# A change to a kernel

A Trainium2 kernel in Tile for eight cores. Each change is traced through the code before it is run; then its result is given, and at the end why.

## The inputs

From the reference program:

~~~python
kernel_name = 'mk_conv_preact_d2_conv_nhwc256_f69d02'
~~~

The reference program's inputs, by name, type and shape, before any split over the cores:

~~~text
x: bfloat16 [8, 64, 64, 256]
L0_conv_dw_w: bfloat16 [3, 3, 1, 256]
L0_conv_dw_b: bfloat16 [256]
L0_conv_om_w: bfloat16 [256, 864]
L0_conv_om_b: bfloat16 [864]
L0_conv_vp_w: bfloat16 [256, 256]
L0_conv_vp_b: bfloat16 [256]
L0_conv_op_w: bfloat16 [256, 256]
L1_conv_kernel: bfloat16 [3, 3, 256, 256]
L1_conv_bias: bfloat16 [256]
~~~

## The kernel

This version passes the check below. Parts that the changes do not touch are left out, as marked.

~~~python
from contextlib import ExitStack
import numpy as np
import concourse.bass as bass
import concourse.tile as tile
from concourse import mybir
from concourse.replica_groups import get_cc_xor_peer_info
BF = mybir.dt.bfloat16
F32 = mybir.dt.float32
U16 = mybir.dt.uint16
I32 = mybir.dt.int32
ALU = mybir.AluOpType
AF = mybir.ActivationFunctionType
AX = mybir.AxisListType
PSUM = bass.MemoryType.PSUM
def input_shard_spec():
    return {"x": (("core_a", "core_b", "hbm"), None, None, None)}
def _consts():
    ident = np.eye(128, dtype=np.float32)
    sh = np.zeros((128, 5, 64), np.float32)
    for i in range(2):
        for a in range(5):
            for p in range(64):
                q = p + a - 2
                if 0 <= q < 64:
                    sh[64 * i + p, a, q] = 1.0
    g8 = np.kron(np.eye(16, dtype=np.float32), np.ones((8, 8), np.float32))
    X = sum(np.eye(64, k=k, dtype=np.float32) for k in (-1, 0, 1))
    m0 = np.block([[X, X], [X, X]])
    z = np.zeros((64, 64), np.float32)
    mm = np.block([[z, z], [X, z]])
    mp = np.block([[z, X], [z, z]])
    e0 = np.zeros((128, 128), np.float32)
    e0[0, :] = 1.0
    e0[64, :] = 1.0
    cb = np.concatenate([ident, sh.reshape(128, 320), -sh.reshape(128, 320), e0], axis=1)
    cf = np.concatenate([g8, m0, mm, mp], axis=1)
    return cb.astype(np.float32), cf.astype(np.float32)
def _win(ap, dims, part=None):
    return bass.AP(tensor=ap.tensor, offset=ap.offset, ap=[part or list(ap.ap[0])] + [list(d) for d in dims])
def kernel(tc, ins, outs):
    nc = tc.nc
    out = outs[0]
    x = ins["x"][:, :, :, :].rearrange("n h w c -> (n h w) c").rearrange("(t p) c -> p t c", p=128)
    of = out[:, :, :, :].rearrange("n h w c -> n (h w) c")
    cb_np, cf_np = _consts()
    cb_d = nc.inline_tensor(cb_np, name="cb_tab")
    cf_d = nc.inline_tensor(cf_np, name="cf_tab")
    PE, ACT, DVE, POOL, SP = (
        mybir.EngineType.PE, mybir.EngineType.Activation, mybir.EngineType.DVE, mybir.EngineType.Pool, mybir.EngineType.SP,
    )
    with ExitStack() as top:
        P = lambda name, bufs=1, **kw: top.enter_context(tc.tile_pool(name=name, bufs=bufs, **kw))
        cpool = P("const")
        late = P("late")
        big = late.tile([128, 8, 2048], BF, name="big")
        xT = big[:].bitcast(F32).rearrange("p g (k n) -> p g k n", k=2)
        sums = late.tile([128, 2, 2, 8], F32, name="sums")
        viol = late.tile([128, 8, 3], F32, name="viol")
        neg1 = late.tile([128, 1], F32, name="neg1")
        nc.vector.memset(neg1[:], -1.0)
        warm = late.tile([128, 1], F32, name="warm")
        nc.scalar.activation(out=warm[:], in_=neg1[:], func=AF.Sqrt, scale=-1.0)
        cb = cpool.tile([128, 896], BF, name="cb")
        cf = cpool.tile([128, 512], F32, name="cf")
        ident = cb[:, 0:128]
        sh = cb[:, 128:448].rearrange("p (a q) -> p a q", a=5)
        shn = cb[:, 448:768].rearrange("p (a q) -> p a q", a=5)
        e0 = cb[:, 768:896]
        g8 = cf[:, 0:128]
        bm = [cf[:, 128:256], cf[:, 256:384], cf[:, 384:512]]
        ones = cpool.tile([128, 128], BF, name="ones")
        opw = cpool.tile([128, 2, 256], BF, name="opw")
        kb = cpool.tile([128, 9, 2, 256], BF, name="kb")
        alphab = cpool.tile([128, 256], F32, name="alphab")
        biasc = cpool.tile([128, 2], F32, name="biasc")
        with ExitStack() as l0:
            LP = lambda name, bufs=1, **kw: l0.enter_context(tc.tile_pool(name=name, bufs=bufs, **kw))
            per = LP("per")
            V = per.tile([128, 36, 256], BF, name="V")
            omw = per.tile([128, 4, 2, 27, 16], BF, name="omw")
            ombr = per.tile([128, 2, 27, 16], BF, name="ombr")
            xnp = per.tile([128, 2, 66, 66], BF, name="xnp")
            vpw = per.tile([128, 2, 8, 32], BF, name="vpw")
            vpbb = per.tile([128, 8, 32], BF, name="vpbb")
            diag = per.tile([128, 2, 9, 64], BF, name="diag")
            dwb = per.tile([128, 4], F32, name="dwb")
            with ExitStack() as pro:
                PP = lambda name, bufs=1, **kw: pro.enter_context(tc.tile_pool(name=name, bufs=bufs, **kw))
                pre = PP("pre")
                xR = pre.tile([128, 32, 256], BF, name="xR")
                omraw = pre.tile([128, 4, 864], BF, name="omraw")
                omb = pre.tile([128, 864], BF, name="omb")
                vpraw = pre.tile([128, 2, 256], BF, name="vpraw")
                rows = pre.tile([128, 256], BF, name="rows")
                vpb = pre.tile([128, 256], BF, name="vpb")
                dwc = pre.tile([128, 2, 11], F32, name="dwc")
                nc.gpsimd.dma_start(out=cb[:], in_=cb_d[:, :])
                nc.vector.memset(rows[:], 0.0)
                nc.sync.dma_start(out=rows[0:9, :], in_=ins["L0_conv_dw_w"][:, :, :, :].rearrange("a b o c -> (a b o) c"))
                nc.sync.dma_start(out=rows[9:10, :], in_=ins["L0_conv_dw_b"][:].rearrange("(o c) -> o c", o=1))
                nc.sync.dma_start(out=rows[10:11, :], in_=ins["L1_conv_bias"][:].rearrange("(o c) -> o c", o=1))
                for q in range(8):
                    nc.sync.dma_start(out=xR[:, 4 * q : 4 * q + 4, :], in_=x[:, 4 * q : 4 * q + 4, :])
                nc.vector.memset(omb[:], 0.0)
                nc.vector.memset(ones[:], 1.0)
# ... lines 106 to 126 left out
                with tc.tile_pool(name="ps0", bufs=1, space=PSUM) as ps0:
                    pR = ps0.tile([128, 2, 16], F32, name="pR")
                    for k in range(2):
                        nc.tensor.matmul(out=pR[:, k, 0:11], lhsT=rows[:, 128 * k : 128 * k + 128], rhs=ident[:, 0:11], start=True, stop=True)
                    pR2 = ps0.tile([128, 4], F32, name="pR2")
# ... lines 132 to 144 left out
                    bst = pre.tile([128, 2, 8, 6], F32, name="bst")
                    for q in range(8):
                        for k in range(2):
                            pt = ps0.tile([128, 512], BF, name="pt", bufs=4)
# ... lines 149 to 159 left out
                    mv1 = pre.tile([128, 2, 2], F32, name="mv1")
                    for k in range(2):
                        nc.vector.bn_aggr(out=mv1[:, k, :], in_=bst[:, k, :, :])
                    m21 = pre.tile([128, 2], F32, name="m21")
                    nc.vector.tensor_tensor(out=m21[:], in0=mv1[:, :, 0], in1=mv1[:, :, 0], op=ALU.mult)
                    nc.vector.tensor_tensor(out=mv1[:, :, 1], in0=mv1[:, :, 1], in1=m21[:], op=ALU.add)
                    rstd1 = pre.tile([128, 2], F32, name="rstd1")
                    nb1 = pre.tile([128, 2], F32, name="nb1")
                    pw = ps0.tile([128, 512], F32, name="pw")
                    for t in range(3):
                        nc.tensor.matmul(out=pw[:], lhsT=ident, rhs=big[:, 6:8, 768:1024], start=True, stop=True)
                    pg = ps0.tile([128, 4], F32, name="pg")
# ... lines 172 to 174 left out
                    mg = pre.tile([128, 2, 2], F32, name="mg")
# ... lines 176 to 199 left out
            def dw(r, k, pool, dst, off):
                pd = pool.tile([128, 2, 512], F32, name="po")
# ... lines 202 to 211 left out
                for i in range(2):
                    q = 2 * k + i
                    nc.scalar.activation(
                        out=dst[:, 2 * r : 2 * r + 2, off + 256 * q : off + 256 * q + 256], in_=pd[:, i, :].rearrange("p (g n) -> p g n", g=2),
                        func=AF.Identity, bias=dwb[:, q : q + 1], scale=1.0,
                    )
            with ExitStack() as mn:
                MP = lambda name, bufs=1, **kw: mn.enter_context(tc.tile_pool(name=name, bufs=bufs, reuse_waits="tile", **kw))
                w1 = MP("w1")
                w2 = MP("w2", 2)
                apool = MP("apool", 10)
                pso = MP("pso", 2, space=PSUM)
                psf = MP("psf", 1, space=PSUM)
                psm = MP("psm", 2, space=PSUM)
                mn.enter_context(tc.manual_schedule())
                st = [dict() for _ in range(9)]
                NP = lambda g, ax: (2, 2, 2, 1, 1)[ax] if g < 7 else 1
                def binarize():
                    pal = psm.tile([128, 256], F32, name="pm")
                    kf = kb[:].rearrange("p a b n -> p (a b) n")
                    for h in range(2):
                        T = w2.tile([128, 4, 4, 256], BF, name="Pt")
                        ka = _win(T[:, 0:1], [[256, 9], [1, 256]])
                        nc.vector.tensor_scalar(
                            out=ka.bitcast(U16), in0=kf[:, 9 * h : 9 * h + 9, :].bitcast(U16), scalar1=0x7FFF, scalar2=None, op0=ALU.bitwise_and
                        )
                        for t in range(9):
                            nc.tensor.matmul(
                                out=pal[:], lhsT=ones[:], rhs=_win(T[:, t // 4 : t // 4 + 1, t % 4, :], [[1, 256]]), start=(h + t == 0), stop=(h * 8 + t == 16)
                            )
                    nc.scalar.activation(out=alphab[:], in_=pal[:], func=AF.Copy, scale=4.0 / (2304.0 * 2304.0))
                def vrow(r):
                    pv = psm.tile([128, 2, 256], F32, name="pm")
                    hs, ps = ((1,), slice(64, 128)) if r < 0 else ((0,), slice(0, 64)) if r >= 32 else ((0, 1), slice(0, 128))
                    for d in range(2):
                        for k in range(2):
                            for h in hs:
                                nc.tensor.matmul(
                                    out=pv[64 * h : 64 * h + 64, d, :], lhsT=xnp[:, k, r + d + 1 + 32 * h, 1:65], rhs=vpw[:, k, :, :],
                                    start=(k == 0), stop=(k == 1), skip_group_check=True,
                                )
                    nc.vector.tensor_tensor(
                        out=V[ps, r + 2 : r + 4, :], in0=pv[ps, :, :],
                        in1=vpbb[ps].rearrange("p (o c) g -> p o (c g)", o=1).to_broadcast([ps.stop - ps.start, 2, 256]), op=ALU.add,
                    )
                def om(g, part):
                    D = st[g]
                    if part == 0:
                        D["M"] = w2.tile([128, 9, 4, 32], BF, name="Mm")
                        D["P"] = w2.tile([128, 18, 4, 32], BF, name="Pp")
                        D["N"] = w2.tile([128, 18, 4, 32], BF, name="Nn")
                        D["C"] = w2.tile([128, 9, 4, 32], BF, name="Cc")
                    u, gh = divmod(part, 2)
                    po = pso.tile([128, 2, 512], F32, name="po")
                    for q in range(5):
                        for j in range(2):
                            s = slice(64 * j, 64 * j + 64)
                            nc.tensor.matmul(
                                out=po[:, j, 0:432],
                                lhsT=big[s, g, 1024 + 256 * q + 128 * u : 1152 + 256 * q + 128 * u] if q < 4 else e0[s, :],
                                rhs=omw[s, q, gh, :, :] if q < 4 else ombr[s, gh, :, :], start=(q == 0), stop=(q == 4),
                            )
                    dst = lambda T: T[:].rearrange("p c (h u) g -> p h u c g", u=2)[:, :, u, :, 16 * gh : 16 * gh + 16]
                    src = lambda lo, hi: po[:, :, lo:hi].rearrange("p h (c g) -> p h c g", g=16)
                    nc.scalar.activation(out=dst(D["C"]), in_=src(0, 144), func=AF.Abs)
                    nc.scalar.activation(out=dst(D["N"]), in_=src(0, 288), func=AF.Relu, scale=-1.0)
                    if g == 0:
                        nc.vector.tensor_copy(out=dst(D["M"]), in_=src(288, 432))
                        nc.vector.tensor_scalar(out=dst(D["P"]), in0=src(0, 288), scalar1=0.0, scalar2=None, op0=ALU.max)
                    else:
                        nc.scalar.copy(out=dst(D["M"]), in_=src(288, 432))
                        nc.scalar.activation(out=dst(D["P"]), in_=src(0, 288), func=AF.Relu)
                fl = lambda T: T[:].rearrange("p c u g -> p (c u g)")
                def wp(g):
                    D = st[g]
                    Cy = fl(D["C"])
                    nc.vector.tensor_scalar(out=Cy, in0=Cy, scalar1=-1.0, scalar2=1.0, op0=ALU.mult, op1=ALU.add)
                    MY = w1.tile([128, 3, 9, 128], BF, name="MY")
                    for a, T in enumerate((fl(D["N"])[:, 0:1152], Cy, fl(D["P"])[:, 0:1152])):
                        nc.vector.tensor_tensor(out=MY[:, a, :, :].rearrange("p k n -> p (k n)"), in0=fl(D["M"]), in1=T, op=ALU.mult)
                    D["W"] = [MY]
                    for b, T in enumerate((D["N"], D["P"])):
                        W = w1.tile([128, 3, 9, 128], BF, name=f"W{b}")
                        nc.vector.tensor_tensor(
                            out=W[:].rearrange("p a k n -> p a (k n)"), in0=MY[:].rearrange("p a k n -> p a (k n)"),
                            in1=fl(T)[:, 1152:2304].rearrange("p (o n) -> p o n", o=1).to_broadcast([128, 3, 1152]), op=ALU.mult,
                        )
                        D["W"].append(W)
                def check(g, n):
                    D = st[g]
                    junk = w1.tile([128, 1152], BF, name="junk")
                    T = (fl(D["C"]), fl(D["N"])[:, 1152:2304], fl(D["P"])[:, 1152:2304])[n]
                    nc.scalar.activation(
                        out=junk[:], in_=T, func=AF.Relu, scale=1.0 if n else -1.0, bias=neg1[:, 0:1] if n else 0.0, accum_out=viol[:, g, n : n + 1]
                    )
                def ax_(g, ax):
                    D = st[g]
                    M1, Wn, Wp = D["W"]
                    pa = pso.tile([128, 2, 512], F32, name="po")
# ... lines 311 to 321 left out
                    A = apool.tile([128, 5, 2, 2, 32], BF, name="A")
# ... lines 323 to 327 left out
                def prod(g, ax, pool):
                    D = st[g]
# ... lines 330 to 334 left out
                    T = w2.tile([128, 2, 4, 256], BF, name="Pq") if pool else w2.tile([128, 4, 4, 256], BF, name="Pt")
# ... lines 336 to 342 left out
                def fin(g, ax, pool):
                    D = st[g]
                    if "pf" not in D:
                        D["pf"], D["n"] = psf.tile([128, 2, 512], F32, name="pf"), 0
# ... lines 347 to 356 left out
                def out0(g):
                    D = st[g]
                    D["oG"] = w1.tile([128, 4, 256], BF, name="oG")
                    nc.scalar.copy(out=D["oG"][:].rearrange("p u c -> p (u c)"), in_=D["pf"][:].rearrange("p h n -> p (h n)"))
                def out1(g):
                    D = st[g]
                    oG = D["oG"]
                    pt = psm.tile([128, 2, 4, 128], BF, name="pm")
                    for k in range(2):
                        for hu in range(4):
                            nc.tensor.transpose(out=pt[:, k, hu, :], in_=oG[:, hu, 128 * k : 128 * k + 128], identity=ident)
                    D["oT"] = w1.tile([128, 2, 512], BF, name="oT")
                    nc.scalar.copy(out=D["oT"][:].rearrange("p k n -> p (k n)"), in_=pt[:].rearrange("p k u n -> p (k u n)"))
                def out2(g):
                    D = st[g]
                    pxs = []
                    for co in range(2):
                        px = psm.tile([128, 512], F32, name="pm")
                        nc.tensor.matmul(out=px[:], lhsT=ident, rhs=big[:, g, 512 * co : 512 * co + 512], start=True, stop=False)
                        for k in range(2):
                            nc.tensor.matmul(out=px[:], lhsT=opw[:, k, 128 * co : 128 * co + 128], rhs=D["oT"][:, k, :], start=False, stop=(k == 1))
                        pxs.append(px)
                    for co in range(2):
                        nc.scalar.activation(out=xT[:, g, co, :], in_=pxs[co][:], func=AF.Copy, accum_out=sums[:, 0, co, g : g + 1])
                def sq(g):
                    for co in range(2):
                        junk = w1.tile([128, 1152], BF, name="junk")
                        nc.scalar.activation(out=junk[:, 0:512], in_=xT[:, g, co, :], func=AF.Square, accum_out=sums[:, 1, co, g : g + 1])
# ... lines 385 to 401 left out
                for g in range(8):
                    n1, n2 = g + 1 < 8, g + 2 < 8
                    for ax in range(5):
                        prod(g, ax, True)
                    if g == 0:
                        for ax in range(3):
                            prod(g, ax, False)
                    elif n1:
                        wp(g + 1)
                    seq = "o0 t d o1 o2 x p0 a0 f0 v0 o3 f1 a1 q c0 v1 p1 f2 a2 c1 p2 a3 c2 f3 p3 a4 p4 f4"
                    if g == 0:
                        seq = "m0 f0 m1 f1 p0 m2 f2 m3 p1 b w s d o0 p2 o1 a0 v0 o2 a1 c0 v1 a2 c1 o3 a3 c2 f3 p3 a4 p4 f4"
                    elif g == 7:
                        seq = "t f0 f1 p0 x q v0 f2 v1 p1 p2 f3 p3 p4 f4"
                    if g > 0:
                        out0(g - 1)
                        for ax in range(2):
                            prod(g, ax, False)
                    for it in seq.split():
                        n = int(it[1]) if len(it) > 1 else 0
                        if it[0] == "o" and n2:
                            om(g + 2, n)
                        elif it[0] == "m":
                            om(g + 1, n)
                        elif it[0] == "s":
                            nc.vector.tensor_scalar(out=kb[:], in0=kb[:], scalar1=0.0, scalar2=0.5, op0=ALU.is_gt, op1=ALU.subtract)
                        elif it[0] == "w":
                            wp(g + 1)
                        elif it[0] == "b":
                            binarize()
                        elif it[0] == "t" and g > 0:
                            out1(g - 1)
                        elif it[0] == "x" and g > 0:
                            out2(g - 1)
                        elif it[0] == "q" and g > 0:
                            sq(g - 1)
                        elif it[0] == "d" and g < 4:
                            dw(2 + g // 2, g % 2, pso, big, 1024)
                        elif it[0] == "p":
                            fin(g, n, True)
                        elif it[0] == "f":
                            fin(g, n, False)
                        elif it[0] == "a" and n1:
                            ax_(g + 1, n)
                        elif it[0] == "c" and n1:
                            check(g + 1, n)
                        elif it[0] == "v":
                            if n1:
                                vrow(4 * g + 6 + 2 * n)
                            for ax in ((2,), (3, 4))[n] if g else ((3,), (4,))[n]:
                                prod(g, ax, False)
                out0(7)
# ... lines 454 to 456 left out
            with ExitStack() as sl:
                SP_ = lambda name, bufs=1, **kw: sl.enter_context(tc.tile_pool(name=name, bufs=bufs, **kw))
                vt = SP_("vt")
                vp = SP_("vp", space=PSUM)
                vs = vt.tile([128, 1], F32, name="vs")
                vi = vt.tile([1, 1], I32, name="vi")
                nc.vector.tensor_reduce(out=vs[:], in_=viol[:].rearrange("p a b -> p (a b)"), axis=AX.X, op=ALU.add)
                pv_ = vp.tile([1, 1], F32, name="pv_")
                nc.tensor.matmul(out=pv_[:], lhsT=vs[:], rhs=neg1[:], start=True, stop=True)
                nc.vector.tensor_scalar(out=vi[:], in0=pv_[:], scalar1=0.0, scalar2=None, op0=ALU.is_lt)
                flag = nc.values_load(vi[0:1, 0:1], min_val=0, max_val=1)
                with tc.If(flag > 0, preferred_fallthrough_block=False):
                    _general(nc, tc, ins, x, dw, xnp, V, omw, ombr, e0, opw, ident, xT, sums)
        with ExitStack() as l1:
            LP = lambda name, bufs=1, **kw: l1.enter_context(tc.tile_pool(name=name, bufs=bufs, reuse_waits="tile", **kw))
            q1 = LP("q1")
            hp = q1.tile([128, 3, 2, 66, 64], BF, name="hp")
            ab = q1.tile([128, 2, 4096], BF, name="ab")
            xb = q1.tile([128, 2, 4096], BF, name="xb")
            Kc = q1.tile([128, 32], F32, name="Kc")
            recv = [q1.tile([128, 7, 4, 256], BF, name=f"recv{i}") for i in range(4)]
            nc.vector.memset(hp[:, :, :, 0:66:65, :], -0.5)
            nc.vector.memset(hp[:, 0, :, 1:65, 0:1], -0.5)
            nc.vector.memset(hp[:, 2, :, 1:65, 63:64], -0.5)
            st2 = q1.tile([128, 4], F32, name="st2")
            mean2 = q1.tile([128, 2], F32, name="mean2")
            nmean2 = q1.tile([128, 2], F32, name="nmean2")
            rstd2 = q1.tile([128, 2], F32, name="rstd2")
            ms2 = q1.tile([128, 2], F32, name="ms2")
            rs2 = q1.tile([128, 2, 2], BF, name="rs2")
            beta = q1.tile([128, 34], F32, name="beta")
            nc.vector.memset(beta[:], 0.0)
            ps2 = LP("ps2", 1, space=PSUM)
            q2 = LP("q2", 3)
            psc = LP("psc", 5, space=PSUM)
            psr = LP("psr", 2, space=PSUM)
            nc.vector.tensor_reduce(out=st2[:].rearrange("p (a b) -> p a b", a=2), in_=sums[:], axis=AX.X, op=ALU.add)
            psm2 = ps2.tile([128, 128], F32, name="psm2")
            pg2, pb, pk = psm2[:, 0:4], psm2[:, 32:96].rearrange("p (t n) -> p t n", n=2), psm2[:, 96:128]
            nc.tensor.matmul(out=pg2, lhsT=g8, rhs=st2[:], start=True, stop=True)
            nc.vector.tensor_scalar(out=mean2[:], in0=pg2[:, 0:2], scalar1=1.0 / 32768.0, scalar2=None, op0=ALU.mult)
            nc.vector.tensor_scalar(out=nmean2[:], in0=pg2[:, 0:2], scalar1=-1.0 / 32768.0, scalar2=None, op0=ALU.mult)
            nc.vector.tensor_scalar(out=ms2[:], in0=pg2[:, 2:4], scalar1=1.0 / 32768.0, scalar2=None, op0=ALU.mult)
            xv = lambda k, rc: xT[:, 4 * (rc % 2) : 4 * (rc % 2) + 4, k, 256 * (rc // 2) : 256 * (rc // 2) + 256]
            for rc in range(4):
                rr = slice(1 + 16 * rc, 17 + 16 * rc)
                for k in range(2):
                    nc.vector.tensor_scalar(
                        out=hp[:, 1, k, rr, :].rearrange("p (g y) x -> p g (y x)", y=4), in0=xv(k, rc),
                        scalar1=mean2[:, k : k + 1], scalar2=0.5, op0=ALU.is_gt, op1=ALU.subtract,
                    )
                nc.vector.tensor_copy(out=hp[:, 0, :, rr, 1:64], in_=hp[:, 1, :, rr, 0:63])
                nc.gpsimd.tensor_copy(out=hp[:, 2, :, rr, 0:63], in_=hp[:, 1, :, rr, 1:64])
                for k in range(2):
                    nc.scalar.activation(
                        out=ab[:, k, 1024 * rc : 1024 * rc + 1024].rearrange("p (g n) -> p g n", g=4), in_=xv(k, rc),
                        func=AF.Abs, bias=nmean2[:, k : k + 1],
                    )
            _rstd(nc, q1, mean2[:], ms2[:], rstd2, 1e-5, "b")
            nc.vector.tensor_copy(out=rs2[:, :, 0], in_=rstd2[:])
            nc.vector.tensor_tensor(out=rs2[:, :, 1], in0=rstd2[:], in1=rs2[:, :, 0], op=ALU.subtract)
            for t in range(32):
                for k in range(2):
                    nc.tensor.matmul(
                        out=pb[:, t, :], lhsT=ab[:, k, 128 * t : 128 * t + 128], rhs=rs2[:, k, :], start=(k == 0), stop=(k == 1), skip_group_check=True
                    )
            nc.vector.tensor_reduce(out=beta[:, 1:33], in_=pb, axis=AX.X, op=ALU.add)
            for n, o in ((0, 1), (1, 0), (2, 2)):
                nc.tensor.matmul(out=pk, lhsT=bm[n], rhs=beta[:, o : o + 32], start=(n == 0), stop=(n == 2))
            nc.vector.tensor_copy(out=Kc[:], in_=pk)
            groups = [list(range(8))]
            cc = None
            for pc_i in range(8):
                Y = q2.tile([128, 4, 256], BF, name="Y")
                for k in range(2):
                    o, h = 2 * (pc_i % 4), 256 * (pc_i // 4)
                    nc.vector.tensor_scalar(
                        out=xb[:, k, 512 * pc_i : 512 * pc_i + 512].rearrange("p (g n) -> p g n", g=2), in0=xT[:, o : o + 2, k, h : h + 256],
                        scalar1=biasc[:, k : k + 1], scalar2=None, op0=ALU.add,
                    )
                for tt in range(0, 4, 2):
                    t0 = 4 * pc_i + tt
                    pc = psc.tile([128, 2, 256], F32, name="pc")
                    for d in range(2):
                        n = 0
                        for ky in range(3):
                            for kx in range(3):
                                for k in range(2):
                                    y0 = 2 * (t0 + d) + ky
                                    nc.tensor.matmul(
                                        out=pc[:, d, :], lhsT=hp[:, kx, k, y0 : y0 + 2, :], rhs=kb[:, 3 * ky + kx, k, :],
                                        start=(n == 0), stop=(n == 17), skip_group_check=True,
                                    )
                                    n += 1
                    pr = psr.tile([128, 2, 256], BF, name="pr")
                    for d in range(2):
                        for k in range(2):
                            c0 = 128 * (t0 + d)
                            nc.tensor.transpose(out=pr[:, d, 128 * k : 128 * k + 128], in_=xb[:, k, c0 : c0 + 128], identity=ident)
                    tmp = q2.tile([128, 2, 256], F32, name="tmp")
                    for d in range(2):
                        nc.vector.scalar_tensor_tensor(
                            out=tmp[:, d, :], in0=pc[:, d, :], scalar=Kc[:, t0 + d : t0 + d + 1], in1=alphab[:], op0=ALU.mult, op1=ALU.mult
                        )
                    nc.vector.tensor_tensor(out=Y[:, tt : tt + 2, :], in0=tmp[:], in1=pr[:], op=ALU.add)
                if pc_i % 4 == 0:
                    if cc is not None:
                        ctx.__exit__(None, None, None)
                    ctx = tc.collective(replica_groups=groups, shared_outs=[r[:] for r in recv], sems=4, stream="ab"[pc_i // 4])
                    cc = ctx.__enter__()
                sem, rb = cc.sems[pc_i % 4], recv[pc_i % 4]
                rows_of = lambda r: of[r, 512 * pc_i : 512 * pc_i + 512, :].rearrange("(t p) c -> p t c", p=128)
                inc = {}
                for arm in tc.SwitchCoreId([POOL], n=128):
                    me = arm.logical % 8
                    if me == 0:
                        if pc_i % 4 == 0:
                            cc.wait_entry_barrier(synchronizes=[r[:] for r in recv])
                        continue
                    pi = get_cc_xor_peer_info(arm.logical, me, node_id_4=arm.node_id_4)
                    cc.remote_dma(
                        rb[:, me - 1, :, :], Y[:], remote_sem=sem, pid=pi.peer_pid, routing_id=pi.peer_routing_id, dma_engine_mask=pi.peer_dma_mask
                    )
                    inc[me] = bin(pi.peer_dma_mask).count("1")
                for arm in tc.SwitchCoreId([POOL, SP], n=128):
                    if arm.logical % 8 == 0:
                        nc.sync.dma_start(out=rows_of(0), in_=Y[:])
                        cc.wait_inc(sem, sum(inc.values()), acquire=[rb[:]])
                        for r in range(1, 8):
                            nc.sync.dma_start(out=rows_of(r), in_=rb[:, r - 1, :, :])
            ctx.__exit__(None, None, None)
def _rstd(nc, sb, mean, meansq, rstd, eps, tag):
    v = sb.tile([128, 2], F32, name="var" + tag)
    nc.vector.tensor_tensor(out=v[:], in0=mean, in1=mean, op=ALU.mult)
    nc.vector.tensor_tensor(out=v[:], in0=meansq, in1=v[:], op=ALU.subtract)
    nc.vector.tensor_scalar(out=v[:], in0=v[:], scalar1=0.0, scalar2=eps, op0=ALU.max, op1=ALU.add)
    nc.vector.reciprocal(out=v[:], in_=v[:])
    nc.scalar.activation(out=rstd[:], in_=v[:], func=AF.Sqrt)
def _general(nc, tc, ins, x, dw, xnp, V, omw, ombr, e0, opw, ident, xT, sums):
    PAD, VW = 66, 196
    with ExitStack() as es:
        SB = lambda name, bufs=1, **kw: es.enter_context(tc.tile_pool(name=name, bufs=bufs, **kw))
        sb = SB("gsb")
        ps = SB("gps", space=PSUM)
        vd = nc.dram_tensor("gen_v", [VW, VW, 256], BF)
        md = nc.dram_tensor("gen_m", [128, 1], F32)
        vd = vd[:, :, :]
        md = md[:, :]
        zero = sb.tile([128, 9604], BF, name="zero")
        nc.vector.memset(zero[:], 0.0)
        vf = vd.rearrange("r x c -> (r x c)").rearrange("(b p f) -> b p f", b=8, p=128)
        for b in range(8):
            nc.sync.dma_start(out=vf[b], in_=zero[:])
        for h in range(2):
            nc.sync.dma_start(
                out=vd[PAD + 32 * h : PAD + 32 * h + 32, PAD : PAD + 64, :].rearrange("r x c -> x r c"), in_=V[64 * h : 64 * h + 64, 2:34, :]
            )
        xq = sb.tile([128, 8, 1024], BF, name="xq")
# ... lines 615 to 617 left out
        one = sb.tile([128, 1], F32, name="one")
        nc.vector.memset(one[:], 1.0)
        O = sb.tile([128, 27, 4, 32], F32, name="O")
        ty = sb.tile([128, 9, 128], F32, name="ty")
        tx = sb.tile([128, 9, 128], F32, name="tx")
        A = sb.tile([128, 128], F32, name="A")
        Vs = sb.tile([128, 4, 256], BF, name="Vs")
        pr = sb.tile([128, 4, 256], F32, name="pr")
        acc = sb.tile([128, 4, 256], F32, name="acc")
        accb = sb.tile([128, 4, 256], BF, name="accb")
        mx = sb.tile([128, 2], F32, name="mx")
        mr = sb.tile([1, 128], F32, name="mr")
        lim = sb.tile([1, 4], F32, name="lim")
        limi = sb.tile([1, 4], I32, name="limi")
        limf = sb.tile([1, 4], F32, name="limf")
        start = sb.tile([128, 1], F32, name="start")
        ny = sb.tile([128, 1], F32, name="ny")
        nx = sb.tile([128, 1], F32, name="nx")
        onesf = sb.tile([1, 128], F32, name="onesf")
        nc.vector.memset(onesf[:], 1.0)
        oT = sb.tile([128, 2, 512], BF, name="oT")
        xs = sb.tile([128, 4, 256], BF, name="xs")
        xr = sb.tile([128, 2, 512], BF, name="xr")
        ob = lambda c: O[:, c : c + 9, :, :].rearrange("p k u g -> p k (u g)")
        for g in range(8):
            for part in range(4):
                u, gh = divmod(part, 2)
                po = ps.tile([128, 2, 512], F32, name="po")
# ... lines 646 to 669 left out
            pst = ps.tile([128, 1], F32, name="pst")
# ... lines 671 to 703 left out
            pt = ps.tile([128, 2, 4, 128], BF, name="pt")
# ... lines 705 to 711 left out
            pt2 = ps.tile([128, 2, 4, 128], BF, name="pt")
# ... lines 713 to 716 left out
            for co in range(2):
                px = ps.tile([128, 512], F32, name="px")
# ... lines 719 to 724 left out
~~~

## The check

Each version is built for the chip and then run in the instruction-level simulator with its race detector on. The run must end, and the outputs must be finite and agree with the reference within bounds. A version can fail by a data race, a semaphore race, a deadlock, NaN or inf, wrong values, a read of memory that it has not written, or a refusal by the build. The simulator fills memory that was never written with NaN and refuses most reads of bytes that still belong to an earlier tile. Tile gives a tile its slot at its first write; tiles of one tag take their slots in the order in which the code first writes them, while other ready work may be reordered; a deadlock over slots is found when the kernel is built.

## Change 1, to the kernel above

~~~diff
--- before.py
+++ after.py
@@ -25,8 +25,8 @@
                     sh[64 * i + p, a, q] = 1.0
     g8 = np.kron(np.eye(16, dtype=np.float32), np.ones((8, 8), np.float32))
     X = sum(np.eye(64, k=k, dtype=np.float32) for k in (-1, 0, 1))
-    m0 = np.block([[X, X], [X, X]])
     z = np.zeros((64, 64), np.float32)
+    m0 = np.block([[X, z], [z, X]])
     mm = np.block([[z, z], [X, z]])
     mp = np.block([[z, X], [z, z]])
     e0 = np.zeros((128, 128), np.float32)
@@ -71,6 +71,7 @@
         ones = cpool.tile([128, 128], BF, name="ones")
         opw = cpool.tile([128, 2, 256], BF, name="opw")
         kb = cpool.tile([128, 9, 2, 256], BF, name="kb")
+        kb2 = cpool.tile([128, 3, 2, 256], BF, name="kb2")
         alphab = cpool.tile([128, 256], F32, name="alphab")
         biasc = cpool.tile([128, 2], F32, name="biasc")
         with ExitStack() as l0:
@@ -240,6 +241,17 @@
                                 out=pal[:], lhsT=ones[:], rhs=_win(T[:, t // 4 : t // 4 + 1, t % 4, :], [[1, 256]]), start=(h + t == 0), stop=(h * 8 + t == 16)
                             )
                     nc.scalar.activation(out=alphab[:], in_=pal[:], func=AF.Copy, scale=4.0 / (2304.0 * 2304.0))
+                def signs():
+                    nc.vector.tensor_scalar(out=kb[:], in0=kb[:], scalar1=0.0, scalar2=0.5, op0=ALU.is_gt, op1=ALU.mult)
+                    nc.vector.tensor_scalar(out=kb[:], in0=kb[:], scalar1=0.25, scalar2=None, op0=ALU.subtract)
+                    T = w2.tile([128, 4, 4, 256], BF, name="Pt")
+                    fk = lambda z: z.rearrange("p a b n -> p (a b n)")
+                    k0, k1, k2, u = fk(kb[:, 0:3]), fk(kb[:, 3:6]), fk(kb[:, 6:9]), _win(T[:, 0:1], [[1, 1536]])
+                    nc.vector.tensor_tensor(out=u, in0=k0, in1=k2, op=ALU.add)
+                    nc.vector.tensor_tensor(out=fk(kb2[:]), in0=u, in1=k1, op=ALU.subtract)
+                    nc.vector.tensor_tensor(out=k1, in0=u, in1=k1, op=ALU.add)
+                    for z in (k0, k2):
+                        nc.vector.tensor_scalar(out=z, in0=z, scalar1=2.0, scalar2=None, op0=ALU.mult)
                 def vrow(r):
                     pv = psm.tile([128, 2, 256], F32, name="pm")
                     hs, ps = ((1,), slice(64, 128)) if r < 0 else ((0,), slice(0, 64)) if r >= 32 else ((0, 1), slice(0, 128))
@@ -424,7 +436,7 @@
                         elif it[0] == "m":
                             om(g + 1, n)
                         elif it[0] == "s":
-                            nc.vector.tensor_scalar(out=kb[:], in0=kb[:], scalar1=0.0, scalar2=0.5, op0=ALU.is_gt, op1=ALU.subtract)
+                            signs()
                         elif it[0] == "w":
                             wp(g + 1)
                         elif it[0] == "b":
@@ -470,120 +482,162 @@
         with ExitStack() as l1:
             LP = lambda name, bufs=1, **kw: l1.enter_context(tc.tile_pool(name=name, bufs=bufs, reuse_waits="tile", **kw))
             q1 = LP("q1")
-            hp = q1.tile([128, 3, 2, 66, 64], BF, name="hp")
-            ab = q1.tile([128, 2, 4096], BF, name="ab")
-            xb = q1.tile([128, 2, 4096], BF, name="xb")
-            Kc = q1.tile([128, 32], F32, name="Kc")
-            recv = [q1.tile([128, 7, 4, 256], BF, name=f"recv{i}") for i in range(4)]
-            nc.vector.memset(hp[:, :, :, 0:66:65, :], -0.5)
-            nc.vector.memset(hp[:, 0, :, 1:65, 0:1], -0.5)
-            nc.vector.memset(hp[:, 2, :, 1:65, 63:64], -0.5)
+            q2 = LP("q2", 2)
+            q3 = LP("q3", 3)
+            hk = q1.tile([128, 2, 66, 66], BF, name="hk")
+            T = q1.tile([128, 2, 4, 32, 66], BF, name="T")
+            Kc = q1.tile([128, 2, 16], F32, name="Kc")
+            recv = [q1.tile([128, 7, 4, 256], BF, name=f"recv{i}") for i in range(3)]
+            nc.vector.memset(hk[:, :, 0:66:65, :], -0.5)
+            nc.vector.memset(hk[:, :, 1:65, 0:66:65], -0.5)
             st2 = q1.tile([128, 4], F32, name="st2")
             mean2 = q1.tile([128, 2], F32, name="mean2")
             nmean2 = q1.tile([128, 2], F32, name="nmean2")
             rstd2 = q1.tile([128, 2], F32, name="rstd2")
             ms2 = q1.tile([128, 2], F32, name="ms2")
             rs2 = q1.tile([128, 2, 2], BF, name="rs2")
-            beta = q1.tile([128, 34], F32, name="beta")
+            beta = q1.tile([128, 2, 18], F32, name="beta")
             nc.vector.memset(beta[:], 0.0)
             ps2 = LP("ps2", 1, space=PSUM)
-            q2 = LP("q2", 3)
-            psc = LP("psc", 5, space=PSUM)
-            psr = LP("psr", 2, space=PSUM)
+            psc = LP("psc", 3, space=PSUM)
+            psr = LP("psr", 1, space=PSUM)
             nc.vector.tensor_reduce(out=st2[:].rearrange("p (a b) -> p a b", a=2), in_=sums[:], axis=AX.X, op=ALU.add)
             psm2 = ps2.tile([128, 128], F32, name="psm2")
-            pg2, pb, pk = psm2[:, 0:4], psm2[:, 32:96].rearrange("p (t n) -> p t n", n=2), psm2[:, 96:128]
+            pg2, pb, pk = psm2[:, 0:4], psm2[:, 32:96].rearrange("p (t i n) -> p t i n", n=2, i=2), psm2[:, 96:128].rearrange("p (i t) -> p i t", i=2)
             nc.tensor.matmul(out=pg2, lhsT=g8, rhs=st2[:], start=True, stop=True)
             nc.vector.tensor_scalar(out=mean2[:], in0=pg2[:, 0:2], scalar1=1.0 / 32768.0, scalar2=None, op0=ALU.mult)
             nc.vector.tensor_scalar(out=nmean2[:], in0=pg2[:, 0:2], scalar1=-1.0 / 32768.0, scalar2=None, op0=ALU.mult)
             nc.vector.tensor_scalar(out=ms2[:], in0=pg2[:, 2:4], scalar1=1.0 / 32768.0, scalar2=None, op0=ALU.mult)
-            xv = lambda k, rc: xT[:, 4 * (rc % 2) : 4 * (rc % 2) + 4, k, 256 * (rc // 2) : 256 * (rc // 2) + 256]
-            for rc in range(4):
-                rr = slice(1 + 16 * rc, 17 + 16 * rc)
+            def hrows(g0, n):
                 for k in range(2):
                     nc.vector.tensor_scalar(
-                        out=hp[:, 1, k, rr, :].rearrange("p (g y) x -> p g (y x)", y=4), in0=xv(k, rc),
+                        out=hk[:, k, 1:65, 1:65].rearrange("p (h g y) x -> p h g y x", h=2, y=4)[:, :, g0 : g0 + n],
+                        in0=xT[:, g0 : g0 + n, k, :].rearrange("p g (h y x) -> p h g y x", h=2, x=64),
                         scalar1=mean2[:, k : k + 1], scalar2=0.5, op0=ALU.is_gt, op1=ALU.subtract,
                     )
-                nc.vector.tensor_copy(out=hp[:, 0, :, rr, 1:64], in_=hp[:, 1, :, rr, 0:63])
-                nc.gpsimd.tensor_copy(out=hp[:, 2, :, rr, 0:63], in_=hp[:, 1, :, rr, 1:64])
-                for k in range(2):
-                    nc.scalar.activation(
-                        out=ab[:, k, 1024 * rc : 1024 * rc + 1024].rearrange("p (g n) -> p g n", g=4), in_=xv(k, rc),
-                        func=AF.Abs, bias=nmean2[:, k : k + 1],
-                    )
+            def trans(t0, n):
+                d = lambda k, i: _win(hk[:, k, 2 * t0 + i, :], [[32 * 66, 2], [2 * 66, n], [1, 66]])
+                for j, (a, b, op) in enumerate(((0, 2, ALU.subtract), (1, 2, ALU.add), (2, 1, ALU.subtract), (3, 1, ALU.subtract))):
+                    for k in range(2):
+                        (nc.gpsimd if j == 3 and t0 > 2 else nc.vector).tensor_tensor(
+                            out=T[:, k, j, :, :].rearrange("p (h t) x -> p h t x", h=2)[:, :, t0 : t0 + n, :], in0=d(k, a), in1=d(k, b), op=op
+                        )
+            for k in range(2):
+                nc.vector.tensor_scalar(
+                    out=hk[:, k, 32, 1:65], in0=xT[:, 7, k, 192:256], scalar1=mean2[:, k : k + 1], scalar2=0.5, op0=ALU.is_gt, op1=ALU.subtract
+                )
+            hrows(0, 1)
+            trans(0, 1)
+            hrows(1, 1)
+            trans(1, 2)
+            hrows(2, 2)
+            trans(3, 4)
             _rstd(nc, q1, mean2[:], ms2[:], rstd2, 1e-5, "b")
             nc.vector.tensor_copy(out=rs2[:, :, 0], in_=rstd2[:])
             nc.vector.tensor_tensor(out=rs2[:, :, 1], in0=rstd2[:], in1=rs2[:, :, 0], op=ALU.subtract)
-            for t in range(32):
+            for g in range(8):
+                ab = q2.tile([128, 2, 4, 2, 64], BF, name="ab")
                 for k in range(2):
+                    nc.scalar.activation(
+                        out=ab[:, k], in_=xT[:, g, k, :].rearrange("p (h r x) -> p r h x", h=2, x=64), func=AF.Abs, bias=nmean2[:, k : k + 1]
+                    )
+                for r in range(4):
+                    for k in range(2):
+                        nc.tensor.matmul(
+                            out=pb[:, 2 * g + r // 2, r % 2, :], lhsT=ab[:, k, r].rearrange("p h x -> p (h x)"), rhs=rs2[:, k, :],
+                            start=(k == 0), stop=(k == 1), skip_group_check=True,
+                        )
+            nc.vector.tensor_reduce(out=beta[:, :, 1:17], in_=pb.rearrange("p t i n -> p i t n"), axis=AX.X, op=ALU.add)
+            bd, mm, mp = bm
+            for i, terms in enumerate((
+                ((bd, 0, 1, 16), (bd, 1, 1, 16), (bd, 1, 0, 16), (mp, 1, 16, 1)), ((bd, 1, 1, 16), (bd, 0, 1, 16), (bd, 0, 2, 16), (mm, 0, 1, 1)),
+            )):
+                for n, (m, s_, o, w) in enumerate(terms):
+                    c = 15 if w == 1 and i else 0
                     nc.tensor.matmul(
-                        out=pb[:, t, :], lhsT=ab[:, k, 128 * t : 128 * t + 128], rhs=rs2[:, k, :], start=(k == 0), stop=(k == 1), skip_group_check=True
-                    )
-            nc.vector.tensor_reduce(out=beta[:, 1:33], in_=pb, axis=AX.X, op=ALU.add)
-            for n, o in ((0, 1), (1, 0), (2, 2)):
-                nc.tensor.matmul(out=pk, lhsT=bm[n], rhs=beta[:, o : o + 32], start=(n == 0), stop=(n == 2))
+                        out=pk[:, i, c : c + w], lhsT=m, rhs=beta[:, s_, o : o + w], start=(n == 0), stop=(n >= 2), skip_group_check=True
+                    )
             nc.vector.tensor_copy(out=Kc[:], in_=pk)
             groups = [list(range(8))]
             cc = None
-            for pc_i in range(8):
-                Y = q2.tile([128, 4, 256], BF, name="Y")
+            U = lambda j, kx, k: (kb[:, kx, k, :], kb[:, 3 + kx, k, :], kb2[:, kx, k, :], kb[:, 6 + kx, k, :])[j]
+            pieces = [(2 * n, 2) for n in range(7)] + [(14, 1), (15, 1)]
+            for pc_i, (p0, npair) in enumerate(pieces):
+                Y = q3.tile([128, 2, 2, 256], BF, name="Y")
+                xb = q2.tile([128, 2, 4, 2, 64], BF, name="xb")
+                r0 = 2 * (p0 % 2)
                 for k in range(2):
-                    o, h = 2 * (pc_i % 4), 256 * (pc_i // 4)
-                    nc.vector.tensor_scalar(
-                        out=xb[:, k, 512 * pc_i : 512 * pc_i + 512].rearrange("p (g n) -> p g n", g=2), in0=xT[:, o : o + 2, k, h : h + 256],
-                        scalar1=biasc[:, k : k + 1], scalar2=None, op0=ALU.add,
-                    )
-                for tt in range(0, 4, 2):
-                    t0 = 4 * pc_i + tt
-                    pc = psc.tile([128, 2, 256], F32, name="pc")
-                    for d in range(2):
+                    nc.scalar.activation(
+                        out=xb[:, k, 0 : 2 * npair], in_=xT[:, p0 // 2, k, :].rearrange("p (h r x) -> p r h x", h=2, x=64)[:, r0 : r0 + 2 * npair],
+                        func=AF.Identity, bias=biasc[:, k : k + 1],
+                    )
+                for tp in range(npair):
+                    pc = psc.tile([128, 2, 2, 256], F32, name="pc")
+                    for j, (bank, half) in enumerate(((0, 0), (1, 0), (1, 1), (0, 1))):
                         n = 0
-                        for ky in range(3):
-                            for kx in range(3):
-                                for k in range(2):
-                                    y0 = 2 * (t0 + d) + ky
+                        for kx in range(3):
+                            for k in range(2):
+                                for a in range(2):
                                     nc.tensor.matmul(
-                                        out=pc[:, d, :], lhsT=hp[:, kx, k, y0 : y0 + 2, :], rhs=kb[:, 3 * ky + kx, k, :],
-                                        start=(n == 0), stop=(n == 17), skip_group_check=True,
+                                        out=pc[64 * a : 64 * a + 64, bank, half, :], lhsT=T[:, k, j, 16 * a + p0 + tp, kx : kx + 64], rhs=U(j, kx, k),
+                                        start=(n == 0), stop=(n == 5), skip_group_check=True,
                                     )
-                                    n += 1
+                                n += 1
+                    if p0 + tp == 1:
+                        hrows(4, 2)
+                        trans(7, 4)
+                    if p0 + tp == 4:
+                        hrows(6, 2)
+                        trans(11, 5)
                     pr = psr.tile([128, 2, 256], BF, name="pr")
-                    for d in range(2):
+                    for i in range(2):
                         for k in range(2):
-                            c0 = 128 * (t0 + d)
-                            nc.tensor.transpose(out=pr[:, d, 128 * k : 128 * k + 128], in_=xb[:, k, c0 : c0 + 128], identity=ident)
+                            nc.tensor.transpose(
+                                out=pr[:, i, 128 * k : 128 * k + 128], in_=xb[:, k, 2 * tp + i].rearrange("p h x -> p (h x)"), identity=ident
+                            )
+                    ev = q2.tile([128, 2, 256], F32, name="ev")
+                    nc.scalar.copy(out=ev[:, 0, :], in_=pc[:, 1, 1, :])
+                    od = q2.tile([128, 2, 256], F32, name="od")
+                    nc.vector.tensor_tensor(out=od[:, 0, :], in0=pc[:, 1, 0, :], in1=ev[:, 0, :], op=ALU.add)
+                    nc.vector.tensor_tensor(out=od[:, 1, :], in0=pc[:, 1, 0, :], in1=ev[:, 0, :], op=ALU.subtract)
+                    nc.vector.tensor_tensor(out=od[:], in0=od[:], in1=pc[:, 0, :, :], op=ALU.add)
                     tmp = q2.tile([128, 2, 256], F32, name="tmp")
-                    for d in range(2):
+                    for i in range(2):
                         nc.vector.scalar_tensor_tensor(
-                            out=tmp[:, d, :], in0=pc[:, d, :], scalar=Kc[:, t0 + d : t0 + d + 1], in1=alphab[:], op0=ALU.mult, op1=ALU.mult
+                            out=tmp[:, i, :], in0=od[:, i, :], scalar=Kc[:, i, p0 + tp : p0 + tp + 1], in1=alphab[:], op0=ALU.mult, op1=ALU.mult
                         )
-                    nc.vector.tensor_tensor(out=Y[:, tt : tt + 2, :], in0=tmp[:], in1=pr[:], op=ALU.add)
-                if pc_i % 4 == 0:
+                    nc.vector.tensor_tensor(out=Y[:, tp, :, :], in0=tmp[:], in1=pr[:], op=ALU.add)
+                if pc_i % 3 == 0:
                     if cc is not None:
                         ctx.__exit__(None, None, None)
-                    ctx = tc.collective(replica_groups=groups, shared_outs=[r[:] for r in recv], sems=4, stream="ab"[pc_i // 4])
+                    ctx = tc.collective(replica_groups=groups, shared_outs=[r[:] for r in recv], sems=3, stream="abc"[pc_i // 3])
                     cc = ctx.__enter__()
-                sem, rb = cc.sems[pc_i % 4], recv[pc_i % 4]
-                rows_of = lambda r: of[r, 512 * pc_i : 512 * pc_i + 512, :].rearrange("(t p) c -> p t c", p=128)
+                sem, rb = cc.sems[pc_i % 3], recv[pc_i % 3]
+                nt = 2 * npair
+                dest = lambda r, a: of[r, 2048 * a + 128 * p0 : 2048 * a + 128 * p0 + 128 * npair, :].rearrange("(r x) c -> x r c", x=64)
                 inc = {}
                 for arm in tc.SwitchCoreId([POOL], n=128):
                     me = arm.logical % 8
                     if me == 0:
-                        if pc_i % 4 == 0:
+                        if pc_i % 3 == 0:
                             cc.wait_entry_barrier(synchronizes=[r[:] for r in recv])
                         continue
                     pi = get_cc_xor_peer_info(arm.logical, me, node_id_4=arm.node_id_4)
                     cc.remote_dma(
-                        rb[:, me - 1, :, :], Y[:], remote_sem=sem, pid=pi.peer_pid, routing_id=pi.peer_routing_id, dma_engine_mask=pi.peer_dma_mask
+                        rb[:, me - 1, 0:nt, :], Y[:, 0:npair, :, :].rearrange("p t i c -> p (t i) c"), remote_sem=sem, pid=pi.peer_pid,
+                        routing_id=pi.peer_routing_id, dma_engine_mask=pi.peer_dma_mask,
                     )
                     inc[me] = bin(pi.peer_dma_mask).count("1")
                 for arm in tc.SwitchCoreId([POOL, SP], n=128):
                     if arm.logical % 8 == 0:
-                        nc.sync.dma_start(out=rows_of(0), in_=Y[:])
+                        for a in range(2):
+                            nc.sync.dma_start(out=dest(0, a), in_=Y[64 * a : 64 * a + 64, 0:npair, :, :].rearrange("x t i c -> x (t i) c"))
                         cc.wait_inc(sem, sum(inc.values()), acquire=[rb[:]])
                         for r in range(1, 8):
-                            nc.sync.dma_start(out=rows_of(r), in_=rb[:, r - 1, :, :])
+                            for a in range(2):
+                                nc.sync.dma_start(
+                                    out=dest(r, a), in_=rb[64 * a : 64 * a + 64, r - 1, 0:nt, :]
+                                )
             ctx.__exit__(None, None, None)
 def _rstd(nc, sb, mean, meansq, rstd, eps, tag):
     v = sb.tile([128, 2], F32, name="var" + tag)
~~~

### Trace

1. Hunks in order.
 - Tables: `m0` becomes block diagonal, and `z` moves above it.
 - `cpool` gains `kb2`, 3072 B per partition.
 - `signs()` replaces the single `s` instruction. It rewrites `kb`, fills `kb2` and takes one `Pt` slot of `w2`.
 - Set-up of `l1`: `hp`, full `ab` and full `xb` become `hk` and `T`, with `ab`/`xb` as 2-slot tags. `recv` drops from 4 to 3, `beta` and `Kc` are split by row parity, and the PSUM pools become 1, 3 and 1.
 - `hrows`/`trans` build the transformed input; the beta and K matmuls are re-indexed.
 - Pieces: nine instead of eight, two column-tiled accumulators per group, recombination on ACT/DVE, three collectives with three semaphores, and two output DMAs per row set.

2. Tables. `z` is defined before `m0` uses it. `bm` is read only in the K matmuls, which are rewritten (step 9).

3. `signs()` arithmetic. `is_gt` then `mult` 0.5 gives 0 or 0.5; subtracting 0.25 gives ±0.25. With g=±0.5 the wanted terms are g0, (g0+g1+g2)/2, (g0-g1+g2)/2 and g2. Here `u`=k0+k2, `kb2`=u-k1 and k1=u+k1 give ±0.25 and ±0.75, and k0, k2 doubled give ±0.5. `kb2` reads k1 before k1 is overwritten, and `u` is formed before the doubling. All values are exact in bf16. The in-place operands coincide exactly. `u` spans 1536 of the 4096 elements of the `Pt` tile.

4. Can the extra `Pt` tile deadlock? For g=0 the order of `Pt` writes is prod 0, 1, 2, two in `binarize`, one in `signs`, then prod 3 and 4. The sequence reads `m0 f0 m1 f1 p0 m2 f2 m3 p1 b w s`, so `f0 f1 f2` stand before `b`. The `u` write waits for the first `binarize` tile's nine matmuls; those need only `ka`, written earlier on VectorE. `u` is consumed by VectorE itself before `v0`. No cycle. `binarize` reads raw `kb` before `s` changes it.

5. Space. The main phase now holds about 33000 (`late`), 18440 (`cpool`), 48352 (`per`), 27136 (`w1`), 52224 (`w2`) and 12800 (`apool`), some 192 KB in decimal against about 213 KB usable. The printed tiles leave ample room. `l1` shrinks. PSUM: `pc` is 4 KiB, two banks, times 3 is 6; `pr` one, `psm2` one. That is 8 of 8.

6. Are all `hk` rows written before `trans` reads them? `hrows(g0, n)` writes padded rows 1+4·g0 to 4·(g0+n), and the same plus 32. `trans(t0, n)` reads rows 2·t0 to 2·(t0+n-1)+3, and plus 32.
 - t=0: rows 0..3 and 32..35. Row 0 is memset; row 32 is the separate write from `xT[:, 7, k, 192:256]`, which is h=0, g=7, y=3, image row 31; 33..35 come from `hrows(0,1)`.
 - t=1,2: rows 2..7, with `hrows(1,1)` giving up to 8.
 - t=3..6: rows 6..15, with rows to 16 written.
 - t=7..10: rows 14..23, with `hrows(4,2)` giving 17..24.
 - t=11..15: rows 22..33 and 54..65. 33 is already written, 65 is memset.
 Columns 0 and 65 are memset to -0.5. All reads are covered, and the hand-built window stays inside 66 rows.

7. Timing of `trans`: pairs 7..10 are written after unit 1 and 11..15 after unit 4, before units 7 and 11 read them. The row-32 rewrite stores the same value, and Tile orders the overlap. The GpSimd part of `trans` touches SBUF only. The `trans` operands have three free dimensions. In `hrows` the output has four, of which (g, y) is mergeable; the Trainium skill's SBUF page describes operands with a 4-D layout, so this is plausible as legal.

8. Winograd signs. T0=d0-d2, T1=d1+d2, T2=d2-d1, T3=d3-d1. Output even is m0+m1+m2; odd is m1-m2-(d1-d3)g2, hence m1-m2+m3 with this T3. Placement: j0 bank 0 half 0, j1 bank 1 half 0, j2 bank 1 half 1, j3 bank 0 half 1. `ev` copies m2; `od[0]`=m1+m2, `od[1]`=m1-m2, then `pc[:, 0]` adds m0 and m3. Correct, and each VectorE instruction has one PSUM input.

 Does interleaving `a` within a group break `start`? The Trainium skill's PSUM page says `first_mm` clears a bank only on written 32-partition quadrants. `a=0` touches quadrants 0,1 and `a=1` quadrants 2,3. The next group in a bank starts after the previous one is complete, and clearing bits leaves data. n runs 0..5, matching `stop=(n == 5)`. Different column tiles may write one bank together.

9. Beta and K. `ab[:, k, r]` yields pixels (h, x), landing at `pb[:, 2g+r//2, r%2]`; 16·2·2=64 columns fit 32:96. For even rows, the terms are row 2t, 2t+1 and 2t-1 (offset 0); half 1 at t=0 needs row 31, which `mp` brings from `beta[:, 1, 16]` into partitions 64..127. For odd rows, offset 2 gives 2t+2, and `mm` brings row 32 to column 15 of partitions 0..63. Index 0 and 17 stay zero by the memset. The fourth term has `start=False` after an early `stop`; `last_mm` has no effect, so it accumulates on set bits. The second group's start leaves the first group's data.

10. Pieces. p0=0,2,..,12 have two pairs, then 14 and 15 one. `xb` rows: p0=12 uses group 6, r0=0, four rows; p0=14 group 7, r0=0, two; p0=15 r0=2, two. `xb[:, k, 2*tp+i]` transposes to partitions (h, x), agreeing with `pc`'s 64a+x. `pr` has one slot; the next unit's transposes wait for the `Y` add, which depends on that unit's finished `pc` and `pr`.

11. Communication. Pieces 0..2, 3..5, 6..8 use streams `a`, `b`, `c`, and each semaphore and `recv` serves once per collective. A fresh `tc.collective` lists all `recv` in `shared_outs`, so reuse of a receive buffer is guarded. Small pieces send `0:nt` with nt=2 and read the same `0:nt`. `wait_inc` precedes the reads on SP. `Y` has three slots, each released by its sends and local stores; none waits on a later piece. Destination rows start at 2048a+128·p0, which is (32a+2·p0)·64, and span 128·npair; the last ends at 2048 within each half.

12. Forecast. No step reaches a fault. The riskiest new access is the `hk` row 32 read by `trans(0, 1)`, closed by the explicit `out=hk[:, k, 32, 1:65]`. What remains open is the builder's acceptance of a third stream and of the four-dimensional `hrows` pattern. A pass is expected.

Verdict before the run: it passes the check (chance of passing: 77 in 100).

### Result

The version passed the check.

## Why change 1 passed

A near version read memory that it had not written, or went out of bounds:

~~~text
concourse.bass_interp.WorkerFailure: Worker process crashed during simulation: 1 (exit code 1), 2 (exit code 1), 3 (exit code 1), 4 (exit code 1), 5 (exit code 1), 6 (exit code 1), 7 (exit code 1), 8 (exit code 1)
Worker 1 raised RuntimeError: Attempt to read data for sbuf tensor hk_6173 (id: 301) accessed memory that's potentially conflicting with
- V_118 (line 80, id: 19)
(The other workers' errors are in this exception's `raised`, and on stderr.)
~~~

From that version to this one:

~~~diff
--- before.py
+++ after.py
@@ -523,4 +523,8 @@
                             out=T[:, k, j, :, :].rearrange("p (h t) x -> p h t x", h=2)[:, :, t0 : t0 + n, :], in0=d(k, a), in1=d(k, b), op=op
                         )
+            for k in range(2):
+                nc.vector.tensor_scalar(
+                    out=hk[:, k, 32, 1:65], in0=xT[:, 7, k, 192:256], scalar1=mean2[:, k : k + 1], scalar2=0.5, op0=ALU.is_gt, op1=ALU.subtract
+                )
             hrows(0, 1)
             trans(0, 1)
~~~

The place most likely to break is padded row 32 of `hk`. `trans(0, 1)` takes both image halves through `[[32 * 66, 2], [2 * 66, n], [1, 66]]`, so with `2 * t0 + i` for i up to 3 it reads rows 0..3 and 32..35. `hrows(0, 1)` writes only rows 1..4 and 33..36. Row 32 is image row 31, and its regular writer is `hrows(6, 2)`, which the code issues only after unit 4.

The separate write `out=hk[:, k, 32, 1:65], in0=xT[:, 7, k, 192:256]`, placed before `hrows(0, 1)`, fills columns 1..64 from group 7, half 0, y=3. `memset(hk[:, :, 1:65, 0:66:65], -0.5)` fills columns 0 and 65. The later rewrite by `hrows(6, 2)` computes the same value.

The near version differs only by lacking that write. Its message says a read of `hk` met bytes possibly conflicting with `V`, a tile of the closed `per` pool. The message does not name the reading instruction; by the code it is in `trans(0, 1)`, the only read of row 32 issued before `hrows(6, 2)` writes it. The deciding rule is the check's: most reads of bytes that still belong to an earlier tile are refused, this VectorE read among them.

The other reads are covered by code order: pairs 7..10 read rows 14..23 and 32..33 are not among them, while `hrows(4, 2)` has written through row 24 and, in the lower half, row 56.

On a chip. No chip run of this version is shown, and a pass in the simulator leaves that open.

The trace in hindsight. The forecast was right. Step 6 decided it: it found row 32 outside `hrows(0, 1)` and named the write that fills it, and step 12 ranked that access as the riskiest. In step 6, "t=1,2: rows 2..7" leaves the lower-half rows 34..39 to its general "and plus 32"; `hrows(0, 1)` and `hrows(1, 1)` together cover them, through 40. The pass settles the doubts of step 12 about "a third stream" and the `hrows` pattern as far as build and simulator go. Step 4 leaned on `prod`, partly left out.

To carry over. When whole-buffer preparation is split into pieces issued just before use, list every row each piece reads, both halves of a strided window included, and check that an earlier write in code order covers the border row.
